# A change to a kernel

A Trainium2 kernel in raw Bass. Each change is traced through the code before it is run; then its result is given, and at the end why.

## The inputs

From the reference program:

~~~python
kernel_name = 'mk_macaron_d1_jaxref_r8_32f7de'
~~~

The reference program's inputs, by name, type and shape:

~~~text
L0_attn_x: float32 [8, 512, 128]
L0_attn_q_w: float32 [128, 128]
L0_attn_q_b: float32 [128]
L0_attn_kv_w: float32 [128, 256]
L0_attn_kv_b: float32 [256]
L0_attn_o_w: float32 [128, 128]
L0_attn_o_b: float32 [128]
L0_ffn_ln_gamma: float32 [128]
L0_ffn_ln_beta: float32 [128]
L0_ffn_abel_w: float32 [128, 128]
L0_ffn_abel_b: float32 [128]
L0_ffn_moe_gate_w: float32 [128, 8]
L0_ffn_moe_gate_b: float32 [8]
L0_ffn_ew1: float32 [8, 128, 256]
L0_ffn_eb1: float32 [8, 256]
L0_ffn_ew2: float32 [8, 256, 128]
L0_ffn_eb2: float32 [8, 128]
L0_ffn_gens: float32 [3, 128, 128]
L0_ffn_gc_w: float32 [256, 1]
L0_ffn_gc_b: float32 [1]
~~~

## The kernel

This version passes the check below. Parts that the changes do not touch are left out, as marked.

~~~python
from contextlib import ExitStack
import numpy as np
import concourse.bass as bass
from concourse import mybir
FP32 = mybir.dt.float32
FP32R = mybir.dt.float32r
BF16 = mybir.dt.bfloat16
U32 = mybir.dt.uint32
ALU = mybir.AluOpType
ACT = mybir.ActivationFunctionType
AX = mybir.AxisListType
P = 128
BATCH, SEQ, D = 8, 512, 128
NT = SEQ // P
CH = BATCH
NH = 16
HD = D // NH
NG = 4
NQ = NH // NG
# ... lines 20 to 26 left out
SQUARINGS = 18
TAYLOR = 11
BLOCK = NQ * HD
ROW_MAX = 3 * BLOCK
ROW_BIAS = ROW_MAX + 2 * NQ
Q_PARTS = (0, 0, 1)
K_PARTS = (0, 1, 0)
HALF = NG // 2
AT_STATS = 3
AT_OUT, AT_NORMALISE = (5, 7, 9, 11), (6, 8, 10, 12)
AT_Y_T, AT_Y, AT_OUT_PROJECT, AT_NORM, AT_ADD = 13, 14, 15, 14, 17
AT_X_T, AT_X_HIGH, AT_X_LOW = 16, 17, 18
# ... lines 39 to 47 stand in the diff
    for q in range(0, NQ, 2):
        yield "full", q
        yield "mixed", q
# ... lines 51 to 60 stand in the diff
    def __init__(self, sem, per):
        self.sem, self.per = sem, per
    def value(self, item, step=None):
        return item * self.per + (self.per if step is None else step)
class Run:
    def __init__(self, engine, steps, item):
        self.engine, self.steps, self.item, self.done = engine, steps, item, 0
    def step(self, instruction):
        instruction.then_inc(self.steps.sem, 1)
        self.done += 1
    def join(self):
        self.engine.wait_ge(self.steps.sem, self.steps.value(self.item, self.done))
    def join_alone(self, passed):
        self.join()
        self.engine.sem_inc(passed, 1)
    def end(self):
        assert self.done == self.steps.per, (self.done, self.steps.per)
def macaron_block(nc, x, q_w, q_b, k_w, k_b, v_w, v_b, o_w, o_b, ln_gamma, ln_beta, abel_w, abel_b,
# ... lines 79 to 81 left out
    with ctx:
        def sb(name, shape, dt=FP32):
            return ctx.enter_context(nc.sbuf_tensor(name, shape, dt))
        def bank(name, shape=(P, 512), dt=FP32):
            return ctx.enter_context(nc.psum_tensor(name, list(shape), dt))
        def sem(name):
            return ctx.enter_context(nc.semaphore(name))
        x_all = sb("x_all", [P, CH * NT, D])
        ident = sb("ident", [P, P])
# ... lines 91 to 132 left out
        arena = sb("arena", [P, 2 * NQ * PT_W])
        taken = [0]
        def piece(*shape):
# ... lines 136 to 138 left out
            assert taken[0] <= 2 * NQ * PT_W
# ... lines 140 to 146 left out
        bias_k = piece(NQ, SEQ)
        bias_q = piece(NG, SEQ)
# ... lines 149 to 159 left out
        moe = [piece(NT, D) for _ in range(2)]
        skip, diff = piece(NT, D), piece(NT, D)
        w_pad = piece(NT, P)
        dot = piece(NT, D)
        taken[0] = 0
        pT = [piece(NQ, PT_W) for _ in range(2)]
        xh, qf, kf, yn = z, xn, work[:, 2 * SEQ:3 * SEQ], z
        yT = xn.rearrange("p (t d) -> p t d", t=NT)
        x_hi, x_lo, qs, ks = parts[:, 0, :], parts[:, 1, :], parts[:, 2:4, :], parts[:, 0:2, :]
        qT = [sb(f"qT{i}", [P, NG, SEQ], FP32R) for i in range(2)]
        kZ = [sb(f"kZ{i}", [P, NH, SEQ], FP32R) for i in range(2)]
# ... lines 171 to 177 stand in the diff
        oT = sb("oT", [P, NG, SEQ])
        qs_first, ks_first = oT[:, 0:2, :].bitcast(FP32R), oT[:, 2:4, :].bitcast(FP32R)
        rden = [sb(f"rden{i}", [P, NG, NQ]) for i in range(2)]
        o_flat = oT[:, :, :].rearrange("p a b -> p (a b)")
        gen_sb, gen_T, pow2, rot, pow3_T = (
            o_flat[:, i * NROT * P:(i + 1) * NROT * P].rearrange("p (r n) -> p r n", r=NROT) for i in range(5))
        poly, poly2 = (
            work[:, i * NROT * P:(i + 1) * NROT * P].rearrange("p (r n) -> p r n", r=NROT) for i in range(2))
        norm, norm_all, shrink_m = (sb(n, [P, NROT]) for n in ("norm", "norm_all", "shrink_m"))
        over = sb("over", [P, NROT, SQUARINGS])
        shrink = sb("shrink", [P, NROT, SQUARINGS])
# ... lines 189 to 194 left out
        ps_a, ps_b, ps_o, ps_m = [banks[0], banks[1], banks[4]], banks[2:4], banks[5], banks[6:8]
# ... lines 196 to 244 left out
        fdf = Steps(sem("fdf"), 1)
        aln = Steps(sem("aln"), 14)
        pwa = Steps(sem("pwa"), 1)
        atr = Steps(sem("atr"), 1)
        ahi = Steps(sem("ahi"), 1)
        asp = Steps(sem("asp"), 1)
        qpj, kpj, vpj = Steps(sem("qpj"), 1), Steps(sem("kpj"), 1), Steps(sem("vpj"), 1)
        qev, kev, qhi, khi = (Steps(sem(n), 1) for n in ("qev", "kev", "qhi", "khi"))
        vnx = Steps(sem("vnx"), 1)
        qks = Steps(sem("qks"), 2)
        vev = Steps(sem("vev"), 1)
# ... lines 256 to 265 stand in the diff
        oev = Steps(sem("oev"), NG)
        otr = Steps(sem("otr"), NT)
        yno = Steps(sem("yno"), 2 * NT)
        ytr = Steps(sem("ytr"), 1)
        yev = Steps(sem("yev"), 1)
        opj = Steps(sem("opj"), 1)
        xob = Steps(sem("xob"), 1)
        xat = Steps(sem("xat"), 1)
        block = ctx.enter_context(nc.Block())
        def wait(engine, steps, item, step=None):
            engine.wait_ge(steps.sem, steps.value(item, step))
# ... lines 277 to 289 left out
        def xs(b, t=None):
            if isinstance(b, int):
                return x_all[:, NT * b:NT * b + NT, :] if t is None else x_all[:, NT * b + t, :]
            if t is None:
# ... lines 294 to 298 left out
        def _(sp):
            sp.dma_start(gen_sb, gens.rearrange("r p n -> p r n")).then_inc(ld_gen, 16)
            sp.dma_start(consts[:, :], consts_c).then_inc(ld_gen, 16)
            sp.dma_start(ident[:, :], ident_c).then_inc(ld_gen, 16)
            for dst, src in ((small_w[:, W_AB:W_AB + D], abel_w), (small_w[:, W_Q:W_Q + D], q_w),
                             (small_w[:, W_K:W_K + D], k_w), (small_w[:, W_V:W_V + D], v_w), (small_w[:, W_G:W_G + E], moe_gate_w),
                             (wo_sb[:, :], o_w), (w1_in, ew1.rearrange("e p h -> p e h")),
                             (w2_in, ew2.rearrange("e (j p) d -> p e j d", p=P))):
                sp.dma_start(dst, src).then_inc(ld_w, 16)
            sp.dma_start(x_all[:, :, :], x.rearrange("b (t p) d -> p (b t) d", p=P)).then_inc(ld_x, 16)
            def operands(b, u, h):
                if early(b, 1):
                    sp.wait_ge(bias_in, 2 * (1 + NQ))
                    sp.wait_ge(cst, 7)
                else:
                    wait(sp, sbq, b - 2, UNITS * HALF * (h + 1))
                wait(sp, qks, b)
                groups = slice(HALF * h, HALF * (h + 1))
                sp.dma_start(qT[u][ROW_MAX:ROW_MAX + 2 * NQ, groups, :].bitcast(FP32),
                             zeros_max.bitcast(FP32).unsqueeze(1)
                             .to_broadcast([2 * NQ, HALF, SEQ])).then_inc(opd[h].sem, 16)
                q_src, k_src = (qs_first, ks_first) if early(b, 0) else (qs, ks)
                rows_h = P // 2 * h
                for r in range(3):
                    sp.dma_start(qT[u][BLOCK * r:BLOCK * (r + 1), groups, :].bitcast(FP32),
                                 q_src[rows_h:rows_h + P // 2, Q_PARTS[r], :].bitcast(FP32)).then_inc(opd[h].sem, 16)
                    for q in range(NQ):
# ... lines 326 to 342 stand in the diff
                    maxima(b + 1, 1 - u)
            over_batches(sp, batch)
            ov = out.rearrange("b (t p) d -> p (b t) d", p=P)
            with sp.Fori(0, CH) as c:
                wait(sp, fzb, CH + c)
                sp.dma_start(ov[:, bass.ds(NT * c, NT), :], x_all[:, bass.ds(NT * c, NT), :]).then_inc(stored, 16)
            sp.wait_ge(stored, 16 * CH)
        @block.gpsimd
        def _(pool):
            nc.gpsimd.memset(b2_in, 0.0).then_inc(cst, 1)
            nc.gpsimd.memset(mask_qk[:, :, :], 0.0).then_inc(cst, 1)
# ... lines 354 to 375 left out
            for i, (lo, whole, hi) in enumerate(((small_lo[:, :], small_w, small_hi[:, :]),
                                                 (w1_lo[:, :, :], w1_in, w1_hi[:, :, :]))):
                pool.wait_ge(hi_ok, i + 1)
                nc.gpsimd.tensor_tensor(lo, whole, hi.bitcast(FP32), ALU.subtract).then_inc(lo_ok, 1)
            pool.wait_ge(bias_in, 2 * (1 + NQ))
# ... lines 381 to 391 left out
            def ffn(layer):
                def first_norm(g, c, u):
# ... lines 394 to 396 left out
                    nc.gpsimd.tensor_tensor(y[u], xs(c), mv[:, :, 0:1].to_broadcast([P, NT, D]),
                                            ALU.subtract).then_inc(yn1.sem, 1)
                    wait(pool, yn1, g, 1)
                    nc.gpsimd.tensor_tensor(y[u], y[u], rstd[:, 0, :].unsqueeze(2).to_broadcast([P, NT, D]),
                                            ALU.mult).then_inc(yn1.sem, 1)
                def difference(g, u):
# ... lines 403 to 405 left out
                    nc.gpsimd.tensor_tensor(diff, moe[u], ab[u], ALU.subtract).then_inc(fdf.sem, 1)
                def chunk(c, u, first, last):
                    g = CH * layer + c
                    if not first:
# ... lines 410 to 443 left out
            def batch(b, u, first, later):
                if later >= 1:
                    v_place(b + 1, 1 - u)
                if later == 2:
# ... lines 448 to 459 left out
        def _(act):
            def x_high(b):
# ... lines 462 to 464 left out
                elif early(b, 1):
                    wait(act, vpj, b - 1)
                else:
                    for half in opd:
                        wait(act, half, b - 1)
                nc.scalar.activation(x_hi, ps_m[0][:, :], ACT.Copy).then_inc(ahi.sem, 1)
            def q_k(b):
# ... lines 472 to 474 left out
                elif early(b, 2):
# ... lines 476 to 478 left out
                nc.scalar.activation(qf, ps_m[1][:, :], ACT.Identity, bias=cols[:, C_QBS:C_QBS + 1],
# ... lines 480 to 483 left out
                nc.scalar.activation(kf, ps_m[0][:, :], ACT.Identity,
                                     bias=cols[:, C_KB:C_KB + 1]).then_inc(kev.sem, 1)
            def v_k_high(b):
# ... lines 487 to 489 left out
                nc.scalar.activation(v_next[:, :], ps_m[1][:, :], ACT.Copy).then_inc(vnx.sem, 1)
                wait(act, asp, b)
                wait(act, kev, b)
                dst = ks_first if early(b, 0) else ks
                nc.scalar.activation(dst[:, 0, :], kf, ACT.Copy).then_inc(khi.sem, 1)
            def q_high(b):
# ... lines 496 to 499 left out
                nc.scalar.activation(dst[:, 0, :], qf, ACT.Copy).then_inc(qhi.sem, 1)
# ... lines 501 to 510 left out
            for u in range(2):
                nc.scalar.activation(qT[u][:, :, :], bias_q, ACT.Copy).then_inc(bias_in, 1)
                for g in range(NQ):
                    nc.scalar.activation(kZ[u][:, NG * g:NG * g + NG, :], bias_k[:, g:g + 1, :].to_broadcast([P, NG, SEQ]),
                                         ACT.Copy).then_inc(bias_in, 1)
            act.wait_ge(ld_w, LOADS_W * 16)
            nc.scalar.activation(small_hi[:, :], small_w, ACT.Copy).then_inc(hi_ok, 1)
            nc.scalar.activation(w1_hi[:, :, :], w1_in, ACT.Copy).then_inc(hi_ok, 1)
            act.wait_ge(bias_in, 2 * (1 + NQ))
            for q in range(4):
                act.wait_ge(w2T_pe, q + 1)
                nc.scalar.activation(w2_T[:, 2 * q:2 * q + 2, :, :],
                                     banks[4 + q][:, :].rearrange("p (e j d) -> p e j d", e=2, j=NJ),
                                     ACT.Copy).then_inc(w2T_ok, 1)
            act.wait_ge(w2T_pe, 5)
            nc.scalar.activation(b2_T, banks[3][:, 0:P], ACT.Copy).then_inc(w2T_ok, 1)
# ... lines 527 to 538 left out
            def ffn(layer):
# ... lines 540 to 548 left out
                def w_rows(g):
# ... lines 550 to 552 left out
                    nc.scalar.activation(wT[:, :], ps_w[:, :], ACT.Copy).then_inc(wtc.sem, 1)
                def moe_start(g, u):
# ... lines 555 to 557 left out
                    nc.scalar.activation(moe[u], ps_w[:, :].rearrange("p (t d) -> p t d", t=NT),
                                         ACT.Copy).then_inc(moe0.sem, 1)
# ... lines 560 to 571 left out
                def chunk(c, u, first, last):
# ... lines 573 to 580 left out
                    if not first:
# ... lines 582 to 585 left out
                    elif layer == 0:
# ... lines 587 to 603 left out
            def attention():
                def exp_(b, n):
                    t, i = divmod(n, UNITS)
                    kind, q = list(units())[i]
                    wait(act, sbq, b, n + 1)
                    if i == 0 and not (early(b, 0) and t < 2):
                        act.wait_ge(pv.sem, pv.value(b, t - 1))
                    if kind == "full":
                        dst, src = pT[t % 2][:, q, 0:512], score_bank(b, n)[0][:, :]
                    elif kind == "mixed":
                        dst, src = pT[t % 2][:, q, 512:1024], score_bank(b, n)[0][:, :]
                    else:
# ... lines 616 to 626 stand in the diff
                        wait(act, otr, b - 1)
                    else:
                        for half in opd:
                            wait(act, half, 0)
                    nc.scalar.activation(oT[:, t, :], ps_o[:, :], ACT.Copy).then_inc(oev.sem, 1)
                def y_evac(b):
                    wait(act, ytr, b)
                    if isinstance(b, int) and b == BATCH - 1:
                        wait(act, split, CH)
                    elif isinstance(b, int) and b == BATCH - 2:
                        wait(act, qks, BATCH - 1)
                    else:
                        wait(act, qks, b + 2)
                    nc.scalar.activation(yT, ps_m[0][:, :].rearrange("p (t d) -> p t d", t=NT),
                                         ACT.Copy).then_inc(yev.sem, 1)
                def batch(b, u, first, later):
                    for n in range(N_UNITS):
                        exp_(b, n)
                        if n == 2 and not first:
                            o_evac(b - 1, 3)
                        if n == AT_Y and not first:
                            y_evac(b - 1)
                        if later == 2:
                            if n == AT_X_HIGH:
                                x_high(b + 2)
                            if n == AT_QK:
                                q_k(b + 2)
                                q_high(b + 2)
                            if n == AT_V:
# ... lines 656 to 661 stand in the diff
                            xn_(CH)
                x_high(1)
# ... lines 664 to 670 stand in the diff
            ffn(0)
            attention()
            nc.scalar.activation(cols[:, C_TMP:C_TMP + 1], cols[:, C_BETA:C_BETA + 1],
                                 ACT.Gelu).then_inc(gelu_table, 1)
            ffn(1)
        @block.vector
        def _(dve):
            v = nc.vector
            s = Run(dve, set_dve, 0)
            def hand(semaphore):
                s.join()
# ... lines 682 to 685 left out
            s.step(v.tensor_copy(ident_bf[:, :], ident[:, :]))
# ... lines 687 to 692 left out
            s.join()
            s.step(v.tensor_tensor(shrink[:, :, :], over[:, :, :],
                                   consts[:, SQUARINGS:2 * SQUARINGS].unsqueeze(1)
                                   .to_broadcast([P, NROT, SQUARINGS]), ALU.mult))
            s.join()
            s.step(v.tensor_scalar(shrink[:, :, :], shrink[:, :, :], 1.0, None, ALU.add))
            s.join()
            s.step(v.tensor_reduce(shrink_m[:, :], shrink[:, :, :], AX.X, ALU.min))
            s.join()
            for r in range(NROT):
                s.step(v.tensor_scalar(gen_sb[:, r, :], gen_sb[:, r, :], shrink_m[:, r:r + 1], None, ALU.mult))
# ... lines 704 to 707 left out
            identity = ident[:, :].unsqueeze(1).to_broadcast([P, NROT, P])
# ... lines 709 to 719 left out
            def series(dst, k):
                s.step(v.tensor_scalar(poly, gen_sb, fact[k + 1], None, ALU.mult))
                s.join()
                s.step(v.scalar_tensor_tensor(poly, pow2, fact[k + 2], poly, ALU.mult, ALU.add))
                s.join()
                s.step(v.scalar_tensor_tensor(dst, identity, fact[k], poly, ALU.mult, ALU.add))
                s.join()
# ... lines 727 to 737 left out
            s.step(v.tensor_scalar(cols[:, C_QBS:C_QBS + 1], cols[:, C_QB:C_QB + 1], SCALE, None, ALU.mult))
            s.step(v.tensor_scalar(cols[:, C_GCBH:C_GCBH + 1], cols[:, C_GCB:C_GCB + 1], 0.5, None, ALU.mult))
# ... lines 740 to 746 left out
            def fold_rotation():
# ... lines 748 to 753 left out
                s.join()
# ... lines 755 to 759 left out
                s.join()
                s.step(v.scalar_tensor_tensor(b2_rot[:, :], b2_hi[:, :].bitcast(FP32),
                                              consts[:, 2 * SQUARINGS:2 * SQUARINGS + 1], b2_f, ALU.mult, ALU.add))
                dve.wait_ge(lo_ok, 2)
                s.join()
                dve.sem_inc(w_ready, 1)
            def statistics(run, src):
                for t in range(NT):
                    run.step(v.bn_stats(stat[:, t, :], src(t)))
# ... lines 769 to 771 left out
                run.join()
                run.step(v.tensor_scalar(var[:, 0, :], mv[:, :, 1], EPS, None, ALU.add))
                run.step(v.tensor_scalar(var[:, 1, :], mv[:, :, 1], 1.0 + EPS, EPS * EPS, ALU.mult, ALU.add))
            def normalise_tiles(run, src, rs, dst):
                for t in range(NT):
                    run.step(v.tensor_scalar(dst(t), src(t), mv[:, t, 0:1], rs[:, t:t + 1],
                                             ALU.subtract, ALU.mult))
# ... lines 779 to 782 left out
            def attention_norm(b):
                run = Run(dve, aln, b)
                run.done = 10
                if early(b, 0):
                    wait(dve, tr, CH - 1)
                elif early(b, 2):
# ... lines 789 to 793 left out
                run.end()
            def x_low(b):
                wait(dve, ahi, b)
                v.tensor_tensor(x_lo, ps_m[0][:, :], x_hi.bitcast(FP32), ALU.subtract).then_inc(asp.sem, 1)
            def q_k_low(b):
                q_, k_ = (qs_first, ks_first) if early(b, 0) else (qs, ks)
                wait(dve, qhi, b)
                v.tensor_tensor(q_[:, 1, :], qf, q_[:, 0, :].bitcast(FP32), ALU.subtract).then_inc(qks.sem, 1)
                wait(dve, khi, b)
                v.tensor_tensor(k_[:, 1, :], kf, k_[:, 0, :].bitcast(FP32), ALU.subtract).then_inc(qks.sem, 1)
# ... lines 804 to 808 left out
            def norms(g, c):
                run = Run(dve, ln, g)
                run.done = 10
# ... lines 812 to 814 left out
                elif not early(g, 0):
                    wait(dve, tr, g - 1)
                normalise_tiles(run, lambda t: xs(c, t), rstd[:, 1, :], lambda t: z[:, t, :])
                run.end()
            def split_(g, u):
                run = Run(dve, split, g)
                wait(dve, xnf, g)
                if isinstance(g, int) and g == CH:
                    for half in opd:
                        wait(dve, half, BATCH - 1)
                elif not early(g, 1):
                    wait(dve, up, g - 2)
                run.step(v.tensor_copy(xn_hi[u], xn))
                run.join()
                run.step(v.tensor_tensor(xn_lo[u], xn, xn_hi[u].bitcast(FP32), ALU.subtract))
                run.end()
            def top_two(g):
# ... lines 832 to 843 left out
                run.step(v.tensor_tensor(gap[:, :], top[:, :, 0], top[:, :, 1], ALU.subtract))
# ... lines 845 to 851 left out
            def ffn(layer):
                def expert_weights(g, u):
                    run = Run(dve, route, g)
                    run.done = 10
                    run.join()
                    run.step(v.tensor_copy(top_f[:, :, :], top_i[:, :, 0:2]))
                    run.join()
# ... lines 859 to 862 left out
                    run.step(v.tensor_scalar(w12[:, :, 0], th[:, :], 0.5, 0.5, ALU.mult, ALU.add))
                    run.step(v.tensor_scalar(w12[:, :, 1], th[:, :], -0.5, 0.5, ALU.mult, ALU.add))
                    run.join()
                    for k in range(2):
                        run.step(v.tensor_tensor(pick[:, k, :, :], pick[:, k, :, :],
                                                 w12[:, :, k:k + 1].to_broadcast([P, NT, E]), ALU.mult))
                    run.join()
                    run.step(v.tensor_tensor(w_exp[u][:, :, :], pick[:, 0, :, :], pick[:, 1, :, :], ALU.add))
                    run.join()
                    run.step(v.tensor_copy(w_hi[:, :, :], w_exp[u][:, :, :]))
                    run.join()
# ... lines 874 to 878 left out
                    run.step(v.tensor_tensor(w_pad[:, :, E:2 * E], w_exp[u][:, :, :],
                                             w_hi[:, :, :].bitcast(FP32), ALU.subtract))
                    run.step(v.tensor_copy(w_pad[:, :, 2 * E:3 * E], w_hi[:, :, :].bitcast(FP32)))
                    run.end()
                def accumulate(g, u, e):
# ... lines 884 to 888 left out
                    for t in range(NT):
                        v.scalar_tensor_tensor(moe[u][:, t, :], ps_dn[e % 2][:, t * D:(t + 1) * D],
                                               w_exp[u][:, t, e:e + 1], moe[u][:, t, :],
                                               ALU.mult, ALU.add).then_inc(acc.sem, 1)
                def gate_dots(g, src, row, ins, outs, step):
                    run = Run(dve, fza, g)
                    run.done = step
                    if step:
                        wait(dve, acc, g)
                        run.join()
# ... lines 899 to 902 left out
                    for t in range(NT):
                        run.step(v.tensor_tensor_reduce(out=dot[:, t, :], in0=src[:, t, :], in1=rows[:, row:row + D],
                                                        scale=1.0, scalar=ins(t), op0=ALU.mult, op1=ALU.add,
# ... lines 906 to 910 left out
                def finish_skip(g, c):
                    run = Run(dve, fzb, g)
                    wait(dve, fsk, g)
                    run.step(v.scalar_tensor_tensor(xs(c), skip, 0.5, xs(c), ALU.mult, ALU.add))
                def finish_gate(g, c):
                    run = Run(dve, fzb, g)
                    run.done = 1
                    wait(dve, fth, g)
                    run.step(v.tensor_scalar(gate[:, :], thg[:, :], 0.25, 0.25, ALU.mult, ALU.add))
                    wait(dve, fdf, g)
                    run.join()
                    for t in range(NT):
                        run.step(v.scalar_tensor_tensor(xs(c, t), diff[:, t, :], gate[:, t:t + 1], xs(c, t),
                                                        ALU.mult, ALU.add))
                    run.end()
                def chunk(c, u, first, last):
# ... lines 927 to 929 left out
                    elif layer == 0:
# ... lines 931 to 934 left out
                    elif layer == 0:
# ... lines 936 to 939 left out
                    if not first:
                        finish_skip(g - 1, c - 1)
                    accumulate(g, u, 2)
                    if not first:
# ... lines 944 to 971 left out
                    keep_squares(range(12, 15))
                g0 = CH * layer
                expert_weights(g0, 0)
                if layer == 0:
                    keep_squares(range(15, SQUARINGS))
                    fold_rotation()
                over_chunks(dve, chunk)
                finish_skip(g0 + CH - 1, CH - 1)
                finish_gate(g0 + CH - 1, CH - 1)
            def attention():
                def reduce_(b, n):
# ... lines 983 to 990 stand in the diff
                    elif kind == "mixed":
                        v.tensor_reduce(mx[:, 2, q, t:t + 1], src[:, 0:384], AX.X, ALU.max)
                        v.tensor_reduce(mx[:, 0, q, t:t + 1], src[:, 384:512], AX.X, ALU.max).then_inc(red.sem, 1)
# ... lines 994 to 1011 stand in the diff
                    wait(dve, otr, b, i + 1)
                    src = ps_m[i % 2][:, :].rearrange("p (t q c) -> p t q c", t=NG, q=NQ)
                    if i == 0 and isinstance(b, int) and b == BATCH - 1:
                        wait(dve, tr, CH)
                    elif i == 0 and not early(b, 0):
                        wait(dve, ytr, b - 1)
                    run.step(v.reciprocal(rden[i % 2][:, :, :], src[:, :, :, HD]))
                    run.join()
                    run.step(v.tensor_tensor(yn[:, i, :].rearrange("p (q t c) -> p t q c", t=NG, q=NQ),
                                             src[:, :, :, 0:HD],
                                             rden[i % 2][:, :, :].unsqueeze(3).to_broadcast([P, NG, NQ, HD]), ALU.mult))
                def add_out(b):
                    wait(dve, opj, b)
                    wait(dve, xob, b)
                    v.tensor_tensor(xs(b), ps_m[1][:, :].rearrange("p (t d) -> p t d", t=NT), xs(b),
                                    ALU.add).then_inc(xat.sem, 1)
                def batch(b, u, first, later):
                    for n in range(N_UNITS):
                        if not first:
                            if n in AT_NORMALISE:
                                normalise(b - 1, AT_NORMALISE.index(n))
                            if n == AT_ADD:
                                add_out(b - 1)
                        if later == 2:
                            if n == AT_STATS:
                                attention_stats(b + 2)
                            if n == AT_NORM:
                                attention_norm(b + 2)
                            if n == AT_X_LOW:
# ... lines 1041 to 1049 stand in the diff
                            if n == AT_NORM:
                                norms(CH, 0)
                            if n == AT_X_LOW:
                                split_(CH, 0)
                            if n == AT_QK_PROJECT + 1:
# ... lines 1055 to 1070 stand in the diff
                add_out(BATCH - 1)
            ffn(0)
            wait(dve, fzb, CH - 1)
            attention()
            wait(dve, xat, BATCH - 1)
            ffn(1)
        @block.tensor
        def _(pe):
            mm = nc.tensor.matmul
            def split_product(outp, a_hi, a_lo, b_hi, b_lo):
                mm(outp, a_hi, b_hi, start=True, stop=False)
                mm(outp, a_hi, b_lo, start=False, stop=False)
# ... lines 1083 to 1087 left out
            def each_transposed(bank_, src):
                for r in range(NROT):
                    last = nc.tensor.transpose(banks[bank_][:, r * P:(r + 1) * P], src[:, r, :], ident[:, :])
# ... lines 1091 to 1104 left out
            def transpose_w2(q):
                for i in range(4):
                    e, j = 2 * q + i // 2, i % 2
                    last = nc.tensor.transpose(banks[4 + q][:, i * P:(i + 1) * P], w2_in[:, e, j, :], ident[:, :])
                last.then_inc(w2T_pe, 1)
            def transpose_b2():
                pe.wait_ge(ld_pool, 4 * 16)
                nc.tensor.transpose(banks[3][:, 0:P], b2_in, ident[:, :]).then_inc(w2T_pe, 1)
# ... lines 1113 to 1135 left out
            def transpose_x(b):
# ... lines 1137 to 1140 left out
                elif early(b, 1):
                    wait(pe, khi, b - 1)
                elif early(b, 2):
                    wait(pe, mev, b - 2)
                else:
                    wait(pe, yev, b - 3)
                for t in range(NT):
                    last = nc.tensor.transpose(tile(ps_m[0], t), xh[:, t, :], ident[:, :])
                last.then_inc(atr.sem, 1)
            def project_q_k(b):
# ... lines 1151 to 1153 left out
                elif not early(b, 0):
                    wait(pe, vnx, b - 1)
                split_product(ps_m[1][:, :], small_hi[:, W_Q:W_Q + D], small_lo[:, W_Q:W_Q + D],
                              x_hi, x_lo).then_inc(qpj.sem, 1)
                split_product(ps_m[0][:, :], small_hi[:, W_K:W_K + D], small_lo[:, W_K:W_K + D],
                              x_hi, x_lo).then_inc(kpj.sem, 1)
            def project_v(b):
                wait(pe, qev, b)
                for t in range(NT):
                    last = split_product(tile(ps_m[1], t), tile(x_hi, t), tile(x_lo, t),
# ... lines 1164 to 1167 left out
            def transpose_z(g):
                wait(pe, ln, g)
                if at_turn(g):
                    wait(pe, red, BATCH - 1)
                elif not early(g, 0):
                    wait(pe, xnf, g - 1)
                for t in range(NT):
                    last = nc.tensor.transpose(tile(ps_T, t), z[:, t, :], ident[:, :])
                last.then_inc(tr.sem, 1)
            def abel_logits(g, u):
# ... lines 1178 to 1181 left out
                elif not early(g, 0):
# ... lines 1183 to 1188 left out
            def ffn(layer):
                def transpose_w(g):
# ... lines 1191 to 1193 left out
                    elif not early(g, 0):
                        wait(pe, moe0, g - 1)
                    for t in range(NT):
                        last = nc.tensor.transpose(tile(ps_w, t), w_pad[:, t, :], ident[:, :])
# ... lines 1198 to 1213 left out
                def down(g, e):
# ... lines 1215 to 1217 left out
                    elif not (early(g, 0) and e < 2):
# ... lines 1219 to 1224 left out
                def chunk(c, u, first, last):
# ... lines 1226 to 1239 left out
                    elif layer == 0:
# ... lines 1241 to 1269 left out
            def attention():
# ... lines 1271 to 1280 left out
                def scores_for_max(b, u, n):
                    t, i = divmod(n, UNITS)
                    kind, q = list(units())[i]
                    bank_ = ps_a[n % NA]
                    if n % (N_UNITS // 2) == 0:
                        wait(pe, opd[n // (N_UNITS // 2)], b)
                    if n >= NA:
                        wait(pe, red, b, n - NA + 1)
                    elif not early(b, 0):
                        wait(pe, red, b - 1)
                    else:
                        wait(pe, gel, CH - 1)
                        wait(pe, xnf, CH - 1)
                    head = NG * q + t
                    def rows_keys(outp, query_tile, h, keys, start):
                        mm(outp, qT[u][:, t, query_tile * P:(query_tile + 1) * P], kZ[u][:, h, 0:keys],
                           start=start, stop=False, skip_group_check=(kind != "full"))
                    if kind == "full":
                        rows_keys(bank_[:, :], 3, head, 4 * P, True)
                    elif kind == "mixed":
                        rows_keys(bank_[:, 0:3 * P], 2, head, 3 * P, True)
                        rows_keys(bank_[:, 3 * P:4 * P], 0, head, P, False)
                    else:
# ... lines 1304 to 1309 stand in the diff
                        wait(pe, yev, b - 2)
                    else:
# ... lines 1312 to 1324 stand in the diff
                    elif ring == 2:
                        pe.wait_ge(ex.sem, ex.value(b, n - 1))
                    elif n < 2:
                        wait(pe, ex, b - 1)
                    elif n < ring:
                        wait(pe, red, b)
                    else:
                        wait(pe, ex, b, n - ring + 1)
                    head = NG * q + t
                    def keys_rows(outp, block_, h, start):
                        lo = block_ * P
                        mm(outp, kZ[u][:, h, lo:lo + P], qT[u][:, t, lo:SEQ], start=start, stop=False,
# ... lines 1337 to 1339 left out
                    elif kind == "mixed":
                        keys_rows(bank_[:, 0:P], 3, head, True)
                        keys_rows(bank_[:, P:4 * P], 1, head, False)
                    else:
                        keys_rows(bank_[:, 0:2 * P], 2, head, True)
                        keys_rows(bank_[:, 2 * P:4 * P], 2, head + NG, False)
                    masks(bank_, kind, mask_kq, (0, 0, 0)).then_inc(sbq.sem, 1)
                def values(b, u, t, kb):
# ... lines 1348 to 1354 left out
                    for q in range(NQ):
                        n = SEQ - kb * P
                        last = mm(ps_o[32 * q:32 * q + HD + 1, kb * P:SEQ],
                                  vA[u][:, kb, NG * q + t, :], pT[t % 2][:, q, PT_KB[kb]:PT_KB[kb] + n],
# ... lines 1359 to 1361 left out
                def transpose_o(b, i):
                    if i == 0:
# ... lines 1364 to 1367 left out
                        else:
                            wait(pe, mev, b + 1)
                    elif i == 1:
                        if isinstance(b, int) and b == BATCH - 2:
                            wait(pe, xat, b - 1)
                        elif isinstance(b, int) and b == BATCH - 1:
# ... lines 1374 to 1378 left out
                    for t in range(NG):
                        ins = nc.tensor.transpose(tile(ps_m[i % 2], t), oT[:, t, i * P:(i + 1) * P], ident[:, :])
                    ins.then_inc(otr.sem, 1)
                def transpose_y(b):
                    wait(pe, yno, b)
                    for t in range(NT):
                        ins = nc.tensor.transpose(tile(ps_m[0], t), yn[:, t, :], ident[:, :])
                    ins.then_inc(ytr.sem, 1)
                def project_o(b):
                    wait(pe, yev, b)
                    for t in range(NT):
# ... lines 1390 to 1406 stand in the diff
                                values(b - 1, 1 - u, NG - 1, NT // 2 + n)
                            if n in AT_OUT:
                                transpose_o(b - 1, AT_OUT.index(n))
                            if n == AT_Y_T:
                                transpose_y(b - 1)
                            if n == AT_OUT_PROJECT:
                                project_o(b - 1)
                        if t and i in AT_VALUES:
                            values(b, u, t - 1, AT_VALUES.index(i))
                        if later == 2:
                            if n == AT_X_T:
                                transpose_x(b + 2)
                            if n == AT_QK_PROJECT:
                                project_q_k(b + 2)
                            if n == AT_V_PROJECT:
                                project_v(b + 2)
                        if later >= 1 and n == AT_MAX_T:
                            transpose_max(b + 1)
                        if later == 0:
                            if n == AT_X_T:
# ... lines 1427 to 1433 stand in the diff
                        project_q_k(1)
# ... lines 1435 to 1441 stand in the diff
                for i in range(NT):
                    transpose_o(BATCH - 1, i)
                transpose_y(BATCH - 1)
                project_o(BATCH - 1)
            ffn(0)
            attention()
            ffn(1)
_FFN = ["ln_gamma", "ln_beta", "abel_w", "abel_b", "moe_gate_w", "moe_gate_b", "ew1", "eb1", "ew2", "eb2",
        "gens", "gc_w", "gc_b"]
def by_group(a):
    parts = a.reshape(a.shape[:-1] + (NQ, NG // HALF, HALF, HD))
# ... lines 1453 to 1463 left out
def constants():
    f = np.float32
    i = np.arange(SEQ)
    bias_q = np.zeros((P, NG, SEQ), f)
    bias_k = np.zeros((P, NQ, SEQ), f)
    for q in range(NQ):
        row = ROW_BIAS + 3 * q
        for t in range(NG):
            slope = (NG * q + t + 1) / NH
# ... lines 1473 to 1477 left out
        bias_k[ROW_MAX + 2 * q:ROW_MAX + 2 * (q + 1), q] = 1.0
# ... lines 1479 to 1482 left out
    return {"ident": np.eye(P, dtype=f), "bias_q": bias_q, "bias_k": bias_k, "powers": powers}
# ... lines 1484 to 1496 left out
~~~

## The check

Each version is built for the chip and then run in the instruction-level simulator with its race detector on. The run must end, and the outputs must be finite and agree with the reference within bounds. A version can fail by a data race, a semaphore race, a deadlock, NaN or inf, wrong values, a read of memory that it has not written, or a refusal by the build. The simulator fills memory that was never written with NaN and refuses most reads of bytes that still belong to an earlier tile.

## Change 1, to the kernel above

~~~diff
--- before.py
+++ after.py
@@ -39,9 +39,10 @@
 AT_QK_PROJECT, AT_QK, AT_V_PROJECT, AT_V, AT_LOW = 20, 21, 22, 23, 24
 AT_VALUES = (1, 3, 5, 7)
 AT_MAX_T, AT_MAX = 35, 36
+AT_FIRST_MAX, AT_FIRST_MAX_T, AT_FIRST_MAX_COPY = 13, 14, 15
 UNITS = 10
 N_UNITS = UNITS * NG
-A_SLOTS, A_FIRST = 34, 0
+A_SLOTS = 34
 PT_KB = (0, 640, 1024, 512)
 PT_W = 1280
 def units():
@@ -51,10 +52,11 @@
         yield "full", q + 1
         yield "mixed", q + 1
         yield "pair", q
-def beside(slot):
-    def until(n):
-        return min(N_UNITS, A_FIRST + (N_UNITS - A_FIRST) * n // A_SLOTS)
-    return range(until(slot) if slot else 0, until(slot + 1))
+def beside(slot, b, first):
+    ahead = [(b, n) for n in range(N_UNITS // 2, N_UNITS)] if first else []
+    ahead += [(b + 1, n) for n in range(N_UNITS)]
+    until = [min(len(ahead), len(ahead) * n // A_SLOTS) for n in (slot, slot + 1)]
+    return ahead[until[0]:until[1]]
 def early(item, last):
     return isinstance(item, int) and item <= last
 class Steps:
@@ -171,7 +173,7 @@
         vA = [sb(f"vA{i}", [P, NT, NH, HD + 1]) for i in range(2)]
         mx = sb("mx", [P, NT, NQ, NG])
         mx_h = sb("mx_h", [P, NT, NQ, NG], FP32R)
-        mx2 = sb("mx2", [P, NT, NQ, 2, NG])
+        mx2 = sb("mx2", [P, NT, NG // HALF, NQ, 2, HALF])
         mT_zero = sb("mT_zero", [32 + 2 * NQ, SEQ], FP32R)
         mT, zeros_max = mT_zero[0:32, :], mT_zero[32:32 + 2 * NQ, :]
         v_next = sb("v_next", [P, SEQ])
@@ -256,10 +258,10 @@
         opd = [Steps(sem(f"opd{h}"), 16 * (3 + 3 * NQ + 1)) for h in range(2)]
         sa = Steps(sem("sa"), N_UNITS)
         red = Steps(sem("red"), N_UNITS)
-        mxs = Steps(sem("mxs"), 3)
-        mtr = Steps(sem("mtr"), 1)
-        mev = Steps(sem("mev"), 1)
-        mdm = Steps(sem("mdm"), 16)
+        mxs = Steps(sem("mxs"), 6)
+        mtr = Steps(sem("mtr"), 2)
+        mev = Steps(sem("mev"), 2)
+        mdm = Steps(sem("mdm"), 32)
         sbq = Steps(sem("sbq"), N_UNITS)
         ex = Steps(sem("ex"), N_UNITS)
         pv = Steps(sem("pv"), NG)
@@ -326,17 +328,25 @@
                         row, src = BLOCK * r + HD * q, rows_h + HD * HALF * q
                         sp.dma_start(kZ[u][row:row + HD, NG * q + HALF * h:NG * q + HALF * (h + 1), :].bitcast(FP32),
                                      k_src[src:src + HD * HALF, K_PARTS[r], :].bitcast(FP32)).then_inc(opd[h].sem, 16)
+            def maximum_rows(u, h, src):
+                sp.dma_start(qT[u][ROW_MAX:ROW_MAX + 2 * NQ, HALF * h:HALF * (h + 1), :].bitcast(FP32),
+                             src.bitcast(FP32)).then_inc(mdm.sem, 16)
+            def first_maxima(h):
+                wait(sp, mev, 0, h + 1)
+                maximum_rows(0, h, mT[0:16, :])
             def maxima(b, u):
                 wait(sp, mev, b)
-                sp.dma_start(qT[u][ROW_MAX:ROW_MAX + 2 * NQ, :, :].bitcast(FP32),
-                             mT.bitcast(FP32)).then_inc(mdm.sem, 16)
+                for h in range(NG // HALF):
+                    maximum_rows(u, h, mT[16 * h:16 * (h + 1), :])
             operands(0, 0, 0)
             operands(0, 0, 1)
+            first_maxima(0)
             operands(1, 1, 0)
-            maxima(0, 0)
             def batch(b, u, first, later):
                 if later >= 1:
                     operands(b + 1, 1 - u, 1)
+                if first:
+                    first_maxima(1)
                 if later == 2:
                     operands(b + 2, u, 0)
                 if later >= 1:
@@ -616,11 +626,15 @@
                         dst = pT[t % 2][:, q:q + 2, 1024:PT_W]
                         src = score_bank(b, n)[0][:, :].rearrange("p (h n) -> p h n", h=2)
                     nc.scalar.activation(dst, src, ACT.Exp).then_inc(ex.sem, 1)
+                def first_maxima(h):
+                    wait(act, mtr, 0, h + 1)
+                    if h:
+                        wait(act, mdm, 0, 16)
+                    nc.scalar.activation(mT[0:16, :], ps_m[0][0:16, :], ACT.Copy).then_inc(mev.sem, 1)
                 def maxima(b):
                     wait(act, mtr, b)
-                    if not early(b, 0):
-                        wait(act, mdm, b - 1)
-                    nc.scalar.activation(mT, ps_m[0][0:32, :], ACT.Copy).then_inc(mev.sem, 1)
+                    wait(act, mdm, b - 1)
+                    nc.scalar.activation(mT, ps_m[0][0:32, :], ACT.Copy).then_inc(mev.sem, 2)
                 def o_evac(b, t):
                     act.wait_ge(pv.sem, pv.value(b, t + 1))
                     if not early(b, 0):
@@ -656,6 +670,8 @@
                                 v_k_high(b + 2)
                         if n % UNITS == AT_VALUES[-1] + 1 and n > UNITS:
                             o_evac(b, n // UNITS - 1)
+                        if n == AT_FIRST_MAX_COPY and first:
+                            first_maxima(1)
                         if n == AT_MAX and later >= 1:
                             maxima(b + 1)
                         if n == AT_X_HIGH and later == 0:
@@ -664,7 +680,7 @@
                 q_k(1)
                 q_high(1)
                 v_k_high(1)
-                maxima(0)
+                first_maxima(0)
                 over_batches(act, batch)
                 o_evac(BATCH - 1, 3)
                 y_evac(BATCH - 1)
@@ -983,8 +999,8 @@
                     t, i = divmod(n, UNITS)
                     kind, q = list(units())[i]
                     wait(dve, sa, b, n + 1)
-                    if n == 0 and not early(b, 0):
-                        wait(dve, mxs, b - 1)
+                    if n % (N_UNITS // 2) == 0 and not early(b, 0):
+                        wait(dve, mxs, b - 1, 3 * (n // (N_UNITS // 2) + 1))
                     src = ps_a[n % NA]
                     if kind == "full":
                         v.tensor_reduce(mx[:, 3, q, t:t + 1], src[:, :], AX.X, ALU.max).then_inc(red.sem, 1)
@@ -994,18 +1010,19 @@
                     else:
                         v.tensor_reduce(mx[:, 1, q:q + 2, t], src[:, :].rearrange("p (h n) -> p h n", h=2),
                                         AX.X, ALU.max).then_inc(red.sem, 1)
-                def maxima(b):
+                def maxima(b, h):
                     run = Run(dve, mxs, b)
-                    wait(dve, red, b)
-                    run.step(v.tensor_scalar(mx_h[:, :, :, :], mx[:, :, :, :], -1.0, None, ALU.mult))
-                    run.join()
+                    run.done = 3 * h
+                    wait(dve, red, b, N_UNITS // 2 * (h + 1))
+                    groups = slice(HALF * h, HALF * (h + 1))
+                    mh = mx_h[:, :, :, groups]
                     if not early(b, 0):
                         wait(dve, mtr, b - 1)
-                    mh = mx_h[:, :, :, :].bitcast(FP32)
-                    run.step(v.tensor_copy(mx2[:, :, :, 0, :], mh))
-                    run.step(v.scalar_tensor_tensor(mx2[:, :, :, 1, :], mx[:, :, :, :], -1.0, mh,
-                                                    ALU.mult, ALU.subtract))
-                    run.end()
+                    run.step(v.tensor_scalar(mh, mx[:, :, :, groups], -1.0, None, ALU.mult))
+                    run.join()
+                    run.step(v.tensor_copy(mx2[:, :, h, :, 0, :], mh.bitcast(FP32)))
+                    run.step(v.scalar_tensor_tensor(mx2[:, :, h, :, 1, :], mx[:, :, :, groups], -1.0,
+                                                    mh.bitcast(FP32), ALU.mult, ALU.subtract))
                 def normalise(b, i):
                     run = Run(dve, yno, b)
                     run.done = 2 * i
@@ -1041,9 +1058,11 @@
                                 x_low(b + 2)
                             if n == AT_LOW:
                                 q_k_low(b + 2)
+                        if first and n == AT_FIRST_MAX:
+                            maxima(0, 1)
                         if later >= 1:
-                            for a in beside(n):
-                                reduce_(b + 1, a)
+                            for item, a in beside(n, b, first):
+                                reduce_(item, a)
                         if later == 0:
                             if n == AT_STATS:
                                 stats_(CH, 0)
@@ -1055,16 +1074,17 @@
                                 abel_bias(CH)
                                 top_two(CH)
                     if later >= 1:
-                        maxima(b + 1)
+                        for h in range(NG // HALF):
+                            maxima(b + 1, h)
                 attention_stats(1)
                 attention_norm(1)
-                for n in range(N_UNITS):
+                for n in range(N_UNITS // 2):
                     if n == 5:
                         x_low(1)
                     if n == 12:
                         q_k_low(1)
                     reduce_(0, n)
-                maxima(0)
+                maxima(0, 0)
                 over_batches(dve, batch)
                 for i in range(NT):
                     normalise(BATCH - 1, i)
@@ -1304,6 +1324,17 @@
                         rows_keys(bank_[:, 0:2 * P], 1, head, 2 * P, True)
                         rows_keys(bank_[:, 2 * P:4 * P], 1, head + NG, 2 * P, False)
                     masks(bank_, kind, mask_qk, (3 * P, 2 * P, P)).then_inc(sa.sem, 1)
+                def first_transpose_max(h):
+                    wait(pe, mxs, 0, 3 * (h + 1))
+                    if h:
+                        wait(pe, mev, 0, 1)
+                    else:
+                        wait(pe, kev, 1)
+                    for i in range(NT):
+                        last = nc.tensor.transpose(ps_m[0][0:16, i * P:(i + 1) * P],
+                                                   mx2[:, i, h, :, :, :].rearrange("p q a t -> p (q a t)"),
+                                                   ident[:, :])
+                    last.then_inc(mtr.sem, 1)
                 def transpose_max(b):
                     wait(pe, mxs, b)
                     if isinstance(b, int) and b == BATCH - 1:
@@ -1312,13 +1343,16 @@
                         wait(pe, kev, b + 1)
                     for i in range(NT):
                         last = nc.tensor.transpose(ps_m[0][0:32, i * P:(i + 1) * P],
-                                                   mx2[:, i, :, :, :].rearrange("p g a t -> p (g a t)"), ident[:, :])
-                    last.then_inc(mtr.sem, 1)
+                                                   mx2[:, i, :, :, :, :].rearrange("p h q a t -> p (h q a t)"),
+                                                   ident[:, :])
+                    last.then_inc(mtr.sem, 2)
                 def scores(b, u, n):
                     t, i = divmod(n, UNITS)
                     kind, q = list(units())[i]
                     bank_, ring = score_bank(b, n)
-                    if n == 0:
+                    if early(b, 0) and n % (N_UNITS // 2) == 0:
+                        wait(pe, mdm, b, 16 * (n // (N_UNITS // 2) + 1))
+                    elif n == 0:
                         wait(pe, mdm, b)
                     if early(b, 0) and n < ring:
                         wait(pe, acc, CH - 1)
@@ -1390,17 +1424,16 @@
                         ins = mm(tile(ps_m[1], t), yT[:, t, :], wo_sb[:, :], start=True, stop=True)
                     ins.then_inc(opj.sem, 1)
                 def batch(b, u, first, later):
-                    if later >= 1:
-                        for a in beside(0):
-                            scores_for_max(b + 1, 1 - u, a)
                     if not first:
                         for kb in range(NT // 2):
                             values(b - 1, 1 - u, NG - 1, kb)
                     for n in range(N_UNITS):
                         t, i = divmod(n, UNITS)
-                        if later >= 1 and n:
-                            for a in beside(n):
-                                scores_for_max(b + 1, 1 - u, a)
+                        if later >= 1:
+                            for item, a in beside(n, b, first):
+                                scores_for_max(item, u if item is b else 1 - u, a)
+                        if first and n == AT_FIRST_MAX_T:
+                            first_transpose_max(1)
                         scores(b, u, n)
                         if not first:
                             if n < NT // 2:
@@ -1427,7 +1460,7 @@
                                 transpose_z(CH)
                             if n == AT_QK_PROJECT:
                                 abel_logits(CH, 0)
-                for n in range(N_UNITS):
+                for n in range(N_UNITS // 2):
                     if n == 3:
                         transpose_x(1)
                     if n == 8:
@@ -1435,7 +1468,7 @@
                     if n == 10:
                         project_v(1)
                     scores_for_max(0, 0, n)
-                transpose_max(0)
+                first_transpose_max(0)
                 over_batches(pe, batch)
                 for kb in range(NT):
                     values(BATCH - 1, 1, 3, kb)
~~~

### Trace

1. The diff in order.
- `beside(slot, b, first)` returns (item, n) pairs. In the first batch it holds 20 units of item 0 plus 40 of item 1.
- `mx2` is reshaped to [P, NT, 2, NQ, 2, 2].
- `mxs`, `mtr`, `mev`, `mdm` go to 6, 2, 2 and 32 per item.
- SP: `maximum_rows`, `first_maxima`, and a new order of `operands` and maxima DMAs into `qT`.
- ACT: `first_maxima(h)` copies `ps_m[0][0:16]` to `mT[0:16]`.
- DVE: the `reduce_` wait is per half, `maxima(b, h)` is split, and the prelude has 20 units.
- PE: `first_transpose_max(h)`, a per-half `mdm` wait in `scores`, and a prelude of 20 units.

2. Does `beside` cover each unit once? `len(ahead)` is 60 and the bound is 60*n//34. Slot 0 gives index 0, which is (0,20). Slot 11 gives 19 and 20, which are (0,39) and (1,0). Slot 33 ends at 60, and later slots are clipped to nothing. In other batches there are 40 items, with the same bounds as before. PE picks `u if item is b else 1 - u`; the tuple holds the same object `b`, so item 0 uses buffer 0. Covered.

3. Do the `ps_a` rings hold? (1,0) waits `red` of item 0, value 40, which `reduce_(0,39)` supplies. DVE does that reduction in slot 11 before (1,0). At PE slot 14 the last index is 25, unit (1,5), which waits for `red` 43. DVE reaches that at index 22 in slot 13, after `maxima(0, 1)`. That call needs only `red` 40 and earlier results. No cycle.

4. Is `mx` overwritten too soon? `reduce_(1,0)` waits `mxs` 3, raised by `maxima(0, 0)` in the prelude. `reduce_(1,20)` has index 40 in slot 22 and waits `mxs` 6, supplied at slot 13. Before then item 1 writes only groups 0 and 1, while `maxima(0, 1)` reads groups 2 and 3. `mx_h` and `mx2` are also sliced by half. For b≥1 the `mtr` wait of b-1 precedes both. The join in half 1 waits 6b+4, since `run.done = 3 * h`. Closed.

5. Does the layout match? Columns of `mx2` are (h q a t), so half h fills rows 16h to 16h+15 of `mT`. The DMA target is [8, 2, 512] in order (q a), t, seq, and its source has 16 partitions in order (q a t). The half transpose gives rows 0:16, an output that starts at partition 0. Values land where `bias_k` expects them.

6. Are `ps_m[0]` and `mT` safe? `first_transpose_max(0)` waits `kev` 1. Half 1 waits `mev` value 1. `transpose_x(2)` at n=16 waits `mev` item 0, now 2, so it follows the second copy. ACT copies half 1 only after `mtr` 2 and `mdm` 16, so the first DMA has read `mT`. The second DMA needs `mev` 2, which follows that wait, so `mdm` 16 can come only from the first DMA. Item 1's copy waits `mdm` 32. For b≥1 two DMAs share `mdm`, but every wait asks for the full 32. Increments of 2 on `mtr` and `mev` keep the totals; the Trainium skill's overview says compute semaphores increment by 1, which leaves some doubt about acceptance but names no build error.

7. Are the zero rows read before they are replaced? Half 0 of `qT[0]` is read by units 0 to 19, which `red` 20 covers before `mxs` 3. Half 1 is covered by `red` 40 before `mxs` 6. `scores(0, 20)` waits `mdm` 32. At n=14 PE issues the transpose, ACT copies at n=15, and SP has only `operands(1, 1, 1)` ahead of that DMA. No deadlock.

8. What has moved around `opd`? One item of `opd[h]` is 16*(3+12+1) = 256. The old prelude ran all 40 units, so PE waited at n=20 for `opd[1]` ≥ 256. SP then ran `operands(1, 1, 0)` and `maxima(0, 0)`, whose `wait(sp, mev, b)` followed units 20 to 39. Only after that did batch 0 issue `operands(1, 1, 1)`. So all of item 0's `opd[1]` increments had landed before any of item 1's could start.

9. The new SP order is `operands(0,0,0)`, `operands(0,0,1)`, `first_maxima(0)`, `operands(1,1,0)`, then `operands(1,1,1)`. Does `first_maxima(0)` close the gap? It waits `mev` 1, then `mtr` 1, `mxs` 3, `red` 20 and PE units 0 to 19. The only `opd` wait there is `wait(pe, opd[0], 0)` at n=0. `opd[1]` is first waited at unit (0,20), in slot 0 of batch 0, which SP no longer awaits.

10. Do the waits inside `operands(1,1,1)` close it? They are `bias_in`, `cst` and `wait(sp, qks, b)` with b=1. `qks` of item 1 comes from `q_k_low(1)`, after `qhi(1)` and `khi(1)`. `x_high(1)` takes the branch `early(b, 1)` and waits `vpj` 0, not the `opd` halves. Item 0 sends from `qs_first`/`ks_first` and item 1 from `qs`/`ks`, so those writes have no evident need of `opd[1]` item 0. Some waits in `q_k`, `q_high` and `v_k_high` are left out; no printed line supplies the order.

11. Could queue order supply it? The Trainium skill's DMA page says completion is not FIFO per issuing engine, and that two DMAs in flight sharing one semaphore can satisfy a threshold before the earlier one has fully landed. Here 16 DMAs of item 0 and 16 of item 1 can be in flight on `opd[1]`. PE waits ≥ 256 at unit (0,20), and item 1's increments can fill that count while a `kZ[0]` or `qT[0]` row is missing.

12. Is `opd[0]` exposed likewise? Item 1's group follows `mev` 1, hence PE's wait for `opd[0]` 256. For item 2, `operands(2, 0, 0)` follows `first_maxima(1)`, after `mxs` 6; slot 11's (1,0) wait on `opd[0]` 512 precedes PE's transpose at n=14, so it is ordered. For item 2's half 1, `maxima(1, 1)` on SP follows all item 1 units. Only `opd[1]` between items 0 and 1 is open.

13. The maxima split, layout and bank reuse trace clean. The open place is the lost `mev` ordering between the two `opd[1]` groups, a wait that increments of the wrong item can meet. The detector should meet it at the start of batch 0, before any value error. The forecast is a semaphore race, with the hidden ACT waits as the main doubt.

Verdict before the run: it fails with a semaphore race (chance of passing: 17 in 100).

### Result

The version was refused by the build.

~~~text
AssertionError: scalar_tensor_tensor: out lowers to [[128, 128], [32, 4], [4, 4], [1, 2]], which has 3 free dimensions of more than one element; the compiler back end takes at most two besides the partition dimension (contiguous dimensions merge: slice or rearrange the operand so that they do, or issue one scalar_tensor_tensor per outer index) (the compiler back end: "ScalarTensorTensor instruction requires 2D or 3D inputs")
  line 692, in macaron_block: @block.vector
  line 1094, in _: attention()
  line 1087, in attention: maxima(0, 0)
  line 1024, in maxima: run.step(v.scalar_tensor_tensor(mx2[:, :, h, :, 1, :], mx[:, :, :, groups], -1.0,
~~~

## Trying a fix

The build refuses the `scalar_tensor_tensor` in DVE's `maxima(0, 0)`. In the reshaped `mx2` the steps are 32 for the tile, 16 for the half, 4 for q, 2 for a and 1 for t. With the half fixed, four q of step 4 span 16, not 32, so tile and q no longer merge: [32, 4], [4, 4], [1, 2], three free dimensions against two allowed. The slice by half in that call set it off. A repair must issue it per tile, giving [4, 4], [1, 2]. Only the last of four needs `run.step`, as in the mixed `reduce_`, so `mxs` keeps its counts. The `tensor_copy` before it was accepted. Separately, steps 8 to 11 found `opd[1]` of items 0 and 1 unordered; SP must wait for item 0 before `operands(1, 1, 1)`.

~~~diff
--- before.py
+++ after.py
@@ -343,4 +343,5 @@
             first_maxima(0)
             operands(1, 1, 0)
+            wait(sp, opd[1], 0)
             def batch(b, u, first, later):
                 if later >= 1:
@@ -1022,6 +1023,8 @@
                     run.join()
                     run.step(v.tensor_copy(mx2[:, :, h, :, 0, :], mh.bitcast(FP32)))
-                    run.step(v.scalar_tensor_tensor(mx2[:, :, h, :, 1, :], mx[:, :, :, groups], -1.0,
-                                                    mh.bitcast(FP32), ALU.mult, ALU.subtract))
+                    for i in range(NT):
+                        last = v.scalar_tensor_tensor(mx2[:, i, h, :, 1, :], mx[:, i, :, groups], -1.0,
+                                                      mh[:, i, :, :].bitcast(FP32), ALU.mult, ALU.subtract)
+                    run.step(last)
                 def normalise(b, i):
                     run = Run(dve, yno, b)
~~~

Each per-tile operand has two free dimensions, and the four calls still raise `mxs` once, so its total stays 6. SP's wait for 256 on `opd[1]` depends only on DMAs already issued, so it adds no cycle, and item 1's increments then come after the counted ones. The risks left are the increments of 2 on `mtr` and `mev`, the three-instruction-deep reliance on DVE order behind one increment, and a fault in left-out lines; they weigh less than the two cured. Chance of passing: 77 in 100.

The patched version passed the check.

The run confirms that the build accepts the per-tile calls, and the check passes; it was not run on a chip. The patch cures the refusal and keeps the split. That a repair "must" issue the call per tile was too strong: the message also allows another slice or layout, and one call per `q` would leave the output at [32, 4], [1, 2]. The hunk `wait(sp, opd[1], 0)` was not run alone, so neither the race nor its need is proven. Steps 8 to 11 found no order in the printed lines only: some waits in `q_k`, `q_high` and `v_k_high` are left out, so that hunk rests on lines that are not shown. It gives up the overlap of the two groups on `opd[1]`; the wait could also stand inside `operands`, before its DMAs.

## Why change 1 failed

The case turns on the limit that the message states, counted after contiguous dimensions merge. In the earlier kernel `mx2[:, :, :, 1, :]` had tile step 32 and `q` step 8. Four steps of 8 make 32, so those merged into 16 rows of four values, which kept the output within the limit. The sliced inputs `mx` and `mh` still merge, since their tile step of 16 is four `q` steps of 4, so the output alone breaks the rule.

On a chip. The build refuses this version, so no program exists and nothing reaches a chip.

The trace in hindsight. Step 5 went wrong by omission. It checked where the values of `mx2` land, and never asked whether `v.scalar_tensor_tensor(mx2[:, :, h, :, 1, :]` accepts the new shape. Step 13 then called the maxima split and layout clean, which is false, and its forecast of a semaphore race named the wrong kind of failure. No step counted that operand's free dimensions, though the printed declaration shows the lost merge; the limit itself is stated by the message.

Step 4 also miscounts: `reduce_(1,20)` is index 40, and 60·23//34 = 40, so it falls in slot 23, not 22. The ordering conclusion stands, since `maxima(0, 1)` runs at slot 13.

Step 6's doubt over increments of 2 is settled for the build and simulator: the patched version keeps `mtr` and `mev` at 2.

The fault that steps 8 to 13 suspect on `opd[1]` was never run, because the build refused the version first. In the patched version `wait(sp, opd[1], 0)` puts item 1's increments after all of item 0's, so the pass does not show whether the race was real.

To carry over. When a change alters a tile's layout or the slice that an instruction takes, write the step and count of each sliced vector operand, merge what is contiguous, and compare the remaining free dimensions with that instruction's limit: `scalar_tensor_tensor` took two here, and one call per tile brought its output within that.
